# A change to a kernel

A Trainium2 kernel in raw Bass. Each change is traced through the code before it is run; then its result is given, and at the end why.

## The inputs

The reference program's inputs, by name, type and shape:

~~~text
x: float32 [8, 128, 512]
ctx_4096: float32 [8, 128, 512]
mask_1x1xSxS2_bk0: bool [1, 1, 128, 128]
mask_Bx1x4096_ff1: float32 [8, 1, 512]
g_xattn: float32 [2]
g_ffn: float32 [2]
L0_xattn_Wq: float32 [512, 4096]
L0_xattn_Wk: float32 [512, 1024]
L0_xattn_Wv: float32 [512, 1024]
L0_xattn_Wo: float32 [4096, 512]
L0_ffn_W_base: float32 [512, 512]
L0_ffn_b_base: float32 [512]
L0_ffn_lora_A: float32 [16, 8, 512]
L0_ffn_lora_B: float32 [16, 512, 8]
L0_ffn_router_W: float32 [16, 512]
L0_ffn_router_b: float32 [16]
L0_ffn_domain_prior: float32 [16]
L0_ffn_active: int32 [4]
L1_xattn_Wq: float32 [64, 128]
L1_xattn_bq: float32 [64]
L1_xattn_Wk: float32 [64, 128]
L1_xattn_bk: float32 [64]
L1_xattn_Wv: float32 [64, 128]
L1_xattn_bv: float32 [64]
L1_xattn_Wo: float32 [128, 64]
L1_xattn_bo: float32 [128]
L1_ffn_W_gate: float32 [512, 8]
L1_ffn_b_gate: float32 [8]
L1_ffn_W_e: float32 [8, 512, 512]
L1_ffn_b_e: float32 [8, 512]
~~~

## The kernel

This version passes the check below. Parts that the changes do not touch are left out, as marked.

~~~python
from contextlib import ExitStack
import concourse.bass as bass
from concourse import mybir
F32 = mybir.dt.float32
F32R = mybir.dt.float32r
U8 = mybir.dt.uint8
I32 = mybir.dt.int32
U32 = mybir.dt.uint32
ALU = mybir.AluOpType
ACT = mybir.ActivationFunctionType
AX = mybir.AxisListType
P = 128
B = 8
D = 512
KT = D // P
# ... lines 16 to 25 left out
E1 = H1 * DH
VA = E1 + H1
PATCH = D // P
EX = 8
# ... lines 30 to 36 stand in the diff
HG = H1 // 2
PARTS = 3 * HG * DH
MASKED = 2818572288.0
def flamingo_gated_two_layers(nc, x, ctx, ctx_t, mask_tq, mask_b, g_xattn, g_ffn, wq0, wk0, wv0, wo0,
# ... lines 41 to 43 left out
    with ExitStack() as stack:
# ... lines 45 to 49 left out
        place = [base]
        def sb(name, shape, dt=F32):
            size = 4
            for n in shape[1:]:
                size *= n
            if dt is U8:
                size //= 4
            at = place[0]
            place[0] = at + (size + 31) // 32 * 32
            assert place[0] <= base + ARENA, (name, place[0] - base)
            return nc.alloc_sbuf_tensor_at(name, shape, dt, offset=at)
        def over(name, shape):
            at = place[0]
            raw = sb(name, shape)
            place[0] = at
            return raw
        X = sb("X", [P, B, D])
# ... lines 67 to 72 left out
        ident = sb("ident", [P, P])
# ... lines 74 to 106 left out
        diag = sb("diag", [P, HG + 1])
        wo1g = sb("wo1g", [P, P])
# ... lines 109 to 111 left out
        at_1 = place[0]
# ... lines 113 to 137 left out
        place[0] = at_1
# ... lines 139 to 161 left out
        place[0] = at_1
        w_raw = [sb(f"w_raw{e}", [P, KT, D]) for e in range(EX)]
        place[0] = at_1
        y_in = over("y_in", [P, B, TOP, D])
        w_lo = sb("w_lo", [P, EX, KT, D], F32R)
        at_w_hi = place[0]
        w_hi = sb("w_hi", [P, EX, KT, D], F32R)
        r_d = sb("r_d", [P, 3, D])
# ... lines 170 to 204 left out
        place[0] = at_h
        gx_hi = sb("gx_hi", [P, 2, KT, P], F32R)
        place[0] = at_h2
        gx_lo = sb("gx_lo", [P, 2, KT, P], F32R)
        place[0] = at_xt
        rows_in = sb("rows_in", [P, 3, D])
        hot = sb("hot", [P, B * TOP, P], F32R)
        tile_hot = sb("tile_hot", [P, B * TOP, NC], F32R)
        be_b = sb("be_b", [P, EX, D])
# ... lines 214 to 235 stand in the diff
        o_inv = sb("o_inv", [P, 2, PATCH * H1])
        o_n = sb("o_n", [P, 2, PATCH * E1])
        assert place[0] <= at_1 + 24 * KT * D
        place[0] = at_xt
        k_blk = sb("k_blk", [P, 2, 2, PATCH, HG, P], F32R)
        assert place[0] <= at_xt + 8 * KT * N
        ps = stack.enter_context(nc.psum_tensor("ps", [P, 8, 512], F32))
# ... lines 243 to 264 left out
        hc_ok, keep_ok, pen_ok, pen_raw = sem("hc_ok"), sem("keep_ok"), sem("pen_ok"), sem("pen_raw")
# ... lines 266 to 270 left out
        wo1_ok, ot_mm, ot_ev = sem("wo1_ok"), sem("ot_mm"), sem("ot_ev")
        pt_mm, pt_ok, pv2_mm, oi_ok, on_ok = sem("pt_mm"), sem("pt_ok"), sem("pv2_mm"), sem("oi_ok"), sem("on_ok")
        gelu_ok, c2_mm, om_ok, x3_ok = sem("gelu_ok"), sem("c2_mm"), sem("om_ok"), sem("x3_ok")
        we_in = [sem(f"we_in{e}") for e in range(EX)]
# ... lines 275 to 281 left out
        weh_ok, wel_ok, gate_mm, sel_ok, rank_ok = (sem("weh_ok"), sem("wel_ok"), sem("gate_mm"),
                                                           sem("sel_ok"), sem("rank_ok"))
        y2_mm, td_ok, r_ok, x4_ok, out_done = sem("y2_mm"), sem("td_ok"), sem("r_ok"), sem("x4_ok"), sem("out_done")
        PAD = 2 * H1 * VN + E1 + H1
        PADS = 9
        N_SMALL, N_LATE = 10, 10
# ... lines 288 to 296 stand in the diff
            return t.unsqueeze(1).to_broadcast([t.shape[0], n, t.shape[-1]])
        def start_counts(engine, semaphores):
# ... lines 299 to 302 left out
        def _(sp):
# ... lines 304 to 312 left out
            def load_x(k):
                sp.dma_start(X[:, 2 * k:2 * k + 2, :], x[2 * k:2 * k + 2].rearrange("b t d -> t b d")).then_inc(x_in[k], 16)
# ... lines 315 to 354 left out
            for b in range(B):
                sp.dma_start(mask_bb[:, b, :], mask_b[b, 0:1, :].to_broadcast([P, D])).then_inc(maskb_in, 16)
            sp.dma_start(mask_8[:, :], mask_b.rearrange("b o d -> (b o) d")).then_inc(pen_raw, 16)
            def load_expert(e):
                sp.dma_start(w_raw[e][:, :, :], we[e].rearrange("(k p) n -> p k n", p=P)).then_inc(we_in[e], 16)
            def stack(b):
# ... lines 361 to 371 left out
                if b == 0:
                    sp.wait_ge(pen_ok, CREDIT + 3)
# ... lines 374 to 384 left out
            for b in range(2, B):
                sp.wait_ge(vc_mm, CREDIT + b - 1)
                load_ctx(b, b % 2)
                if b == 2:
                    sp.dma_start(o_t[E1:P, :, :], mask_b.rearrange("b o d -> o b d").to_broadcast([P - E1, B, D])).then_inc(pen_raw, 16)
                stack(b)
                if b - 2 < FIRST:
                    load_expert(b - 2)
            for g in range(2):
                sp.wait_ge(k3_in[g], 48 * B)
                sp.wait_ge(q3_in[g], 48 * B)
# ... lines 396 to 408 stand in the diff
            def tiles_up_to(n):
                few = (n + 1) * N // P
                return [sp.value_load(real_i[0:1, 3 * n + j:3 * n + j + 1], min_val=16 * ((few - j + 2) // 3), max_val=16 * ((NT - j + 2) // 3))
# ... lines 412 to 422 left out
            for b in range(B):
                sp.wait_ge(x4_ok, CREDIT + b + 1)
                sp.dma_start(out[b], X[:, b, :]).then_inc(out_done, 16)
            for j in range(3):
                sp.wait_ge(y_out[j], 16 * ((NT - j + 2) // 3))
            sp.wait_ge(out_done, 16 * B)
        @block.gpsimd
        def _(gp):
            start_counts(gp, (ones_ok, eps_ok, rstd_ok, wkl_ok, wvl_ok, wql_ok, wo_lo_ok, rope_ok, wbl_ok, x2_ok, kz_ok,
# ... lines 432 to 436 left out
            gp.wait_ge(ones_ok, CREDIT + 3)
            def row_scale(n, b, j):
                gp.wait_ge(aggr_ok, CREDIT + B * n + b + 1)
                nc.gpsimd.tensor_tensor(var_eps[:, j:j + 1], mean_var[:, j, 1:2], ln_eps[:, :], ALU.add).then_inc(eps_ok, 1)
                nc.gpsimd.tensor_copy(mean[:, bass.ds(b, 1)], mean_var[:, j, 0:1])
                gp.wait_ge(eps_ok, CREDIT + B * n + b + 1)
                nc.gpsimd.tensor_tensor(rstd[:, bass.ds(b, 1)], var_eps[:, j:j + 1], minus_half[:, 0:1], ALU.pow).then_inc(rstd_ok, 1)
            def lo_part(dst, raw, hi, done):
                nc.gpsimd.tensor_tensor(dst, raw, hi.bitcast(F32), ALU.subtract).then_inc(done, 1)
            def wk_split(g):
                gp.wait_ge(wkh_ok, CREDIT + g + 1)
                lo_part(wk_lo[:, :, :], wk_raw[:, :, :], wk_hi[:, :, :], wkl_ok)
            def wv_split(p):
                gp.wait_ge(wvh_ok, CREDIT + p + 1)
                lo_part(wv_lo[:, :, :], wv_raw[:, :, :], wv_hi[:, :, :], wvl_ok)
            def wq_split(g, k):
                gp.wait_ge(wqh_ok, CREDIT + KT * g + k + 1)
                lo_part(wq_lo[:, k, :], wq_raw[:, k, :], wq_hi[:, k, :], wql_ok)
            def wo_split(g, k):
                gp.wait_ge(wo_hi_ok, CREDIT + G * g + k + 1)
                lo_part(wo_lo[:, k, :], wo_raw[:, k, :], wo_hi[:, k, :], wo_lo_ok)
            def rope_sum(g, r):
                gp.wait_ge(rot_ok, CREDIT + 10 * g + r + 1)
# ... lines 460 to 464 left out
                nc.gpsimd.tensor_tensor(dst, rot_a[:, r % 2, :], rot_b[:, r % 2, :], ALU.add).then_inc(rope_ok, 1)
            def group(g, p, odd, last=False):
# ... lines 467 to 470 left out
                if last:
                    for b in range(B):
                        row_scale(1, b, b % 2)
                        gp.wait_ge(wbh_ok, CREDIT + min(b, KT) + 1)
# ... lines 475 to 503 left out
            def ones_columns():
                gp.wait_ge(va_ok, CREDIT + PADS)
# ... lines 506 to 508 left out
            def mixed(b, j):
                gp.wait_ge(tb_ok, CREDIT + b + 1)
                nc.gpsimd.tensor_tensor(X[:, b, :], X[:, b, :], t_b[:, j, :], ALU.add).then_inc(x2_ok, 1)
            def remainder(b):
                gp.wait_ge(qkh_ok, CREDIT + b + 1)
                lo_part(qk_lo[:, :], qk_raw[:, :], qk_hi[:, :], qkl_ok)
            def keys(b, first=0, end=H1):
                for u in range(first, end):
                    patch, g = divmod(u, 2)
                    if u < 2:
                        gp.wait_ge(k3_in[g], 48 * b + 48)
                    if b >= 2:
                        gp.wait_ge(s2_mm, CREDIT + H1 * (b - 2) + u + 1)
                    nc.gpsimd.tensor_tensor(k_blk[0:PARTS, b % 2, g, patch, :, :], bcast(k3[0:PARTS, g, patch * P:(patch + 1) * P].bitcast(F32), HG),
                                            diag[0:PARTS, 0:HG].unsqueeze(2).to_broadcast([PARTS, HG, P]), ALU.mult).then_inc(kb_ok, 1)
            gp.wait_ge(late_in, 16 * N_LATE)
            mixed(0, 0)
            for b in range(1, B):
# ... lines 527 to 534 left out
                if b == B - 3:
                    keys(0, KT, H1)
                if b == B - 2:
# ... lines 538 to 562 stand in the diff
                nc.gpsimd.indirect_dma_start(rows_in[:, i % 3, :], None, h_rows[:, :],
                                             bass.IndirectOffsetOnAxis(gather_i[:, i:i + 1], 0)).then_inc(rows_ok[i % 3], 16)
            def put_rows(i):
                gp.wait_ge(r_ok, CREDIT + i + 1)
                nc.gpsimd.indirect_dma_start(y_rows[:, :], bass.IndirectOffsetOnAxis(scatter_i[:, i:i + 1], 0),
                                             r_d[:, i % 3, :], None).then_inc(y_out[i % 3], 16)
            gp.wait_ge(hrow_out, 16 * B)
# ... lines 570 to 581 stand in the diff
            small = [
                (ident[:, :], c_ident), (cos[:, :], c_cos), (sin[:, :], c_sin), (mask8[:, :], mask_tq),
                (gates[:, 0:2], g_xattn.unsqueeze(0).to_broadcast([P, 2])),
# ... lines 585 to 590 left out
            assert len(small) == N_SMALL
            for dst, src in small:
                ac.dma_start(dst, src).then_inc(consts_in, 16)
            start_counts(ac, (ot_ev, gates_ok, hth_ok, cth_ok, wkh_ok, wvh_ok, wqh_ok, wo_hi_ok, v_ok, th_ok, ex_ok, ah_ok, wbh_ok,
                              lge_ok, zt_ok, qkh_ok, p_ok, pt_ok, gelu_ok, weh_ok, r_ok, gh_ok, tri_ok))
            def hi_part(dst, raw, done):
                nc.scalar.activation(dst, raw, ACT.Copy).then_inc(done, 1)
            def wk_split(g):
                ac.wait_ge(wk_in, 16 * g + 16)
                hi_part(wk_hi[:, :, :], wk_raw[:, :, :], wkh_ok)
            def wv_split(p):
                ac.wait_ge(wv_in, 16 * p + 16)
                hi_part(wv_hi[:, :, :], wv_raw[:, :, :], wvh_ok)
# ... lines 604 to 612 left out
            def values(p, t, bank=0):
                ac.wait_ge(vp_mm, CREDIT + 4 * p + t + 1)
                nc.scalar.activation(v_ones[:, 2 * t:2 * t + 2, :, 0:P], ps[:, bank + t % 2, :].rearrange("p (b s n) -> p b s n", b=2, s=2),
                                     ACT.Copy, scale=tanh_g[:, 0:1]).then_inc(v_ok, 1)
# ... lines 617 to 621 left out
            def row_hi_first(b):
                ac.wait_ge(ht_mm, CREDIT + b + 1)
                nc.scalar.activation(xt_hi[:, :, b * P:(b + 1) * P], heads(ps[:, 4 + b % 2, :]), ACT.Copy).then_inc(hth_ok, 1)
# ... lines 625 to 647 left out
            def group(g, p, odd, last=False, first=False):
# ... lines 649 to 661 left out
                for b in range(B):
# ... lines 663 to 668 left out
                    nc.scalar.activation(at_hi[:, b % 2, :], ps[:, 6, :], ACT.Copy).then_inc(ah_ok, 1)
# ... lines 670 to 683 left out
            def row_hi(b, j):
# ... lines 685 to 687 left out
                nc.scalar.activation(ht_hi[:, j, :], ps[:, j, :], ACT.Copy).then_inc(hth_ok, 1)
# ... lines 689 to 695 left out
            def round_qk(b):
                ac.wait_ge(qk_ev, CREDIT + b + 1)
                if b >= 1:
                    for g in range(2):
                        ac.wait_ge(k3_in[g], 48 * b)
                    ac.wait_ge(q3_in[1 - b % 2], 48 * (b + b % 2))
                hi_part(qk_hi[:, :], qk_raw[:, :], qkh_ok)
            def zeros(b):
# ... lines 704 to 706 left out
                for n in range(2 * b, min(2 * b + 2, PADS)):
                    part = v_pad[:, n * size:(n + 1) * size].rearrange("p (c n) -> p c n", n=size // 5)
                    nc.scalar.activation(part, bcast(ident[:, 0:size // 5], 5), ACT.Copy, scale=0.0).then_inc(va_ok, 1)
            def mix(b, j, more):
                if more and b >= 1:
# ... lines 712 to 715 left out
                nc.scalar.activation(z_wt[:, j, :], ps[:, 6, 0:P], ACT.Copy).then_inc(zt_ok, 1)
            for b in range(B):
                if b == B - 3:
                    round_qk(0)
                if b == B - 1:
                    round_qk(1)
                mix(b, b % 2, b < B - 1)
                zeros(b)
            def turned(b, u):
                ac.wait_ge(pt_mm, CREDIT + 8 * b + u + 1)
                ac.wait_ge(pv2_mm, CREDIT + 8 * b + u - 1)
                nc.scalar.activation(p_t[:, u % 2, :], ps[:, 4 + u % 2, :], ACT.Copy).then_inc(pt_ok, 1)
# ... lines 728 to 733 stand in the diff
                    ac.wait_ge(pt_mm, CREDIT + 8 * b + u - 1)
                    nc.scalar.activation(p_w[:, u % 2, :], s_sub[:, u % 2, :], ACT.Exp, scale=INV_SQRT_DH).then_inc(p_ok, 1)
                    if u >= 1:
# ... lines 737 to 756 stand in the diff
            gelu(0)
            turned(B - 1, H1 - 1)
            for b in range(1, B - 1):
# ... lines 760 to 767 stand in the diff
                if b >= 1:
# ... lines 769 to 781 stand in the diff
                nc.scalar.activation(gx_hi[:, i % 2, :, :], heads(ps[:, i % 2, :]), ACT.Copy).then_inc(gh_ok, 1)
            def relu(i):
# ... lines 784 to 786 left out
                nc.scalar.activation(r_d[:, i % 3, :], ps[:, 4 + i % 4, :], ACT.Relu, scale=1.0 / TOP).then_inc(r_ok, 1)
            rows_hi(0)
            for i in range(NT):
                if i + 1 < NT:
# ... lines 791 to 793 left out
        def _(ve):
            start_counts(ve, (wo1_ok, ctl_ok, prep_v, cap_ok, stat_ok, aggr_ok, h_ok, htl_ok, rot_ok, e_ok, rec_ok, at_ok, al_ok,
                              x1_ok, bbg_ok, lg_ok, lgm_ok, lgs_ok, lgi_ok, al2_ok, zw_ok, tb_ok, hc_ok, keep_ok, pen_ok, qk_ev,
                              cv_ok, mx_ok, sb_ok, oi_ok, on_ok, x3_ok, sel_ok, rank_ok, td_ok, x4_ok, real_ok, wel_v,
                              slot_ok, hot_ok, glo_ok, y0_ok))
            def row_stats(n, b, j, ready, before=0):
                ve.wait_ge(ready, 16 if n == 0 else CREDIT + before + b + 1)
                nc.vector.bn_stats(stats[:, j, :], X[:, b, :]).then_inc(stat_ok, 1)
# ... lines 802 to 822 left out
            nc.vector.tensor_scalar(prior_e[:, :], prior_b[:, :], 1e-12, None, ALU.add).then_inc(prep_v, 1)
# ... lines 824 to 830 left out
            for k in range(4):
                nc.vector.scalar_tensor_tensor(count[:, k + 1, :], iota[:, :], active_f[:, k:k + 1], count[:, k, :],
                                               ALU.is_equal, ALU.add).then_inc(prep_v, 1)
                ve.wait_ge(prep_v, CREDIT + step + k + 1)
            step += 4
            nc.vector.tensor_scalar(absent[:, :], count[:, 4, :], 0.5, BIG, ALU.is_gt, ALU.mult).then_inc(prep_v, 1)
# ... lines 837 to 874 left out
            nc.vector.tensor_tensor(route_1[:, :], log_prior[:, :], rb[:, :], ALU.add).then_inc(prep_v, 1)
            ve.wait_ge(prep_v, CREDIT + step + 2)
            nc.vector.tensor_scalar(absent2[:, :], absent[:, :], -BIG, None, ALU.add).then_inc(prep_v, 1)
            ve.wait_ge(prep_v, CREDIT + step + 3)
            nc.vector.tensor_tensor(route_bias[:, :], route_1[:, :], absent2[:, :], ALU.add).then_inc(prep_v, 1)
# ... lines 880 to 882 left out
            nc.vector.scalar_tensor_tensor(cap[:, :], maskf[:, :], BIG, cap[:, :], ALU.mult, ALU.add).then_inc(cap_ok, 1)
# ... lines 884 to 891 left out
            def mixed(b, j):
                ve.wait_ge(y_mm, CREDIT + b + 1)
                ve.wait_ge(x2_ok, CREDIT + b - 1)
                nc.vector.scalar_tensor_tensor(t_b[:, j, :], ps[:, 4 + j, :], tanh_g[:, 2:3], bbg[:, :], ALU.mult, ALU.add).then_inc(tb_ok, 1)
            def mix(b, j, first=False, last=False):
                ve.wait_ge(z_mm, CREDIT + b + 1)
                nc.vector.tensor_tensor(lg[:, j, :], ps[:, 2 + j, P:ZR], route_bias[:, :], ALU.add).then_inc(lg_ok, 1)
                ve.wait_ge(lg_ok, CREDIT + b + 1)
                nc.vector.tensor_reduce(lg_max[:, j:j + 1], lg[:, j, :], AX.X, ALU.max, negate=True).then_inc(lgm_ok, 1)
# ... lines 901 to 903 left out
                nc.vector.tensor_tensor_reduce(out=lg_n[:, j, :], in0=lg_e[:, j, :], in1=count[:, 4, :], scale=1.0, scalar=0.0,
                                               op0=ALU.mult, op1=ALU.add, accum_out=lg_sum[:, j:j + 1]).then_inc(lgs_ok, 1)
# ... lines 906 to 917 left out
            def group(g, last=False):
# ... lines 919 to 937 left out
                def add(b):
                    ve.wait_ge(wo_mm, CREDIT + B * g + b + 1)
                    nc.vector.tensor_tensor(X[:, b, :], ps[:, 7, :], X[:, b, :], ALU.add).then_inc(x1_ok, 1)
# ... lines 941 to 978 left out
            def kept(b, j):
                nc.vector.tensor_scalar(keep[:, j, :], mask_bb[:, b, :], 0.0, diag[:, HG:HG + 1], ALU.is_gt, ALU.max).then_inc(keep_ok, 1)
            def evict(b, j, bank=0):
                ve.wait_ge(qk_mm, CREDIT + b + 1)
                ve.wait_ge(qkl_ok, CREDIT + b)
                ve.wait_ge(keep_ok, CREDIT + b + 1)
                nc.vector.scalar_tensor_tensor(qk_raw[:, :], ps[:, bank, :], bqk[:, 0:1], keep[:, j, :], ALU.add, ALU.mult).then_inc(qk_ev, 1)
            def values(b, j):
                ve.wait_ge(vc_mm, CREDIT + b + 1)
                blocks = v_pad[:, j * H1 * VN:j * H1 * VN + H1 * (VN + DH)].rearrange("p (n c) -> p n c", c=VN + DH)
                nc.vector.tensor_tensor(blocks[:, :, 0:VN].rearrange("p n (a w) -> p n a w", w=VA)[:, :, :, 0:DH],
                                        ps[:, 1, 0:PATCH * E1].rearrange("p (a h d) -> p h a d", a=PATCH, h=H1),
                                        bv1_b[:, :].rearrange("p (h d) -> p h d", h=H1).unsqueeze(2).to_broadcast([P, H1, PATCH, DH]),
                                        ALU.add).then_inc(cv_ok, 1)
            def row_max(b, u):
                ve.wait_ge(s2_mm, CREDIT + 8 * b + u + 1)
                nc.vector.tensor_reduce(s_max[:, u % 2, :], heads(ps[:, 2 + u % 2, :]), AX.X, ALU.max).then_inc(mx_ok, 1)
# ... lines 996 to 1000 left out
            def over_sums(b, j):
                o = ps[:, 6 + j, 0:VN].rearrange("p (a w) -> p a w", w=VA)
                ve.wait_ge(pv2_mm, CREDIT + 8 * b + 8)
                nc.vector.reciprocal(o_inv[:, j, :].rearrange("p (a h) -> p a h", a=PATCH), o[:, :, E1:VA]).then_inc(oi_ok, 1)
                ve.wait_ge(oi_ok, CREDIT + b + 1)
                nc.vector.tensor_tensor(o_n[:, j, :].rearrange("p (a h d) -> p a h d", a=PATCH, h=H1),
                                        o[:, :, 0:E1].rearrange("p a (h d) -> p a h d", h=H1),
                                        o_inv[:, j, :].rearrange("p (a h) -> p a h", a=PATCH).unsqueeze(3).to_broadcast([P, PATCH, H1, DH]),
                                        ALU.mult).then_inc(on_ok, 1)
            def batch(b, j, first=False, more=True, last=False):
                for u in range(H1):
                    row_max(b, u)
                    less_max(b, u)
                    if u == 0 and more:
# ... lines 1015 to 1027 stand in the diff
            mix(1, 1)
            for b in range(2, B):
                mix(b, b % 2, last=b == B - 1)
                row_stats(2, b - 2, b % 2, x2_ok)
                if b == 3:
                    nc.vector.memset(wo1g[E1:P, :], 0.0).then_inc(wo1_ok, 1)
                    ve.wait_ge(wo1_ok, CREDIT + 1)
                    nc.vector.tensor_scalar(wo1g[0:E1 + 1, :], wo1[:, :], tanh_g[0:E1 + 1, 1:2], None, ALU.mult).then_inc(wo1_ok, 1)
                    nc.vector.memset(q3[PARTS:PARTS + 1, :, :, :].bitcast(F32), 1.0).then_inc(pen_ok, 1)
                    ve.wait_ge(pen_raw, 16)
                    nc.vector.tensor_scalar(mask_8[:, :], mask_8[:, :], 0.0, MASKED, ALU.is_gt, ALU.mult).then_inc(pen_ok, 1)
                    ve.wait_ge(pen_ok, CREDIT + 2)
# ... lines 1040 to 1045 stand in the diff
                if b == B - 4:
                    evict(0, 0, 7)
                    rows(1, 1, p_w)
                    kept(1, 1)
# ... lines 1050 to 1054 left out
            batch(0, 0, first=True)
            for b in range(1, B):
                batch(b, b % 2, more=b + 2 < B, last=b == B - 1)
# ... lines 1058 to 1071 stand in the diff
                if b >= 4:
                    ve.wait_ge(ht_mm, CREDIT + 2 * B + b - 3)
# ... lines 1074 to 1080 stand in the diff
            attended(1, 1)
            for b in range(2, B):
# ... lines 1083 to 1086 left out
            def choose(half):
# ... lines 1088 to 1090 left out
                nc.vector.tensor_tensor(gl[:, at, :], ps[:, 6 + half, 0:4 * EX].rearrange("p (b e) -> p b e", b=4),
                                        bcast(bg[:, :], 4), ALU.add).then_inc(rank_ok, 1)
# ... lines 1093 to 1096 left out
                nc.vector.tensor_tensor(rank_a[:, at, :, :], other, mine, ALU.is_gt).then_inc(rank_ok, 1)
# ... lines 1098 to 1101 left out
                nc.vector.tensor_tensor(rank_a[:, at, :, :], rank_a[:, at, :, :], rank_b[:, at, :, :], ALU.add).then_inc(rank_ok, 1)
                ve.wait_ge(rank_ok, done + 5)
                nc.vector.tensor_reduce(rank[:, at, :], rank_a[:, at, :, :], AX.X, ALU.add).then_inc(rank_ok, 1)
# ... lines 1105 to 1109 left out
            nc.vector.tensor_reduce(n_e[:, :], ps[:, 0, 0:64].rearrange("p (b e) -> p e b", b=B), AX.X, ALU.add).then_inc(slot_ok, 1)
            ve.wait_ge(slot_ok, CREDIT + 1)
            filled = rank_a[:, 0, :, :]
            nc.vector.tensor_tensor(filled, n_e[:, :].unsqueeze(2).to_broadcast([P, EX, EX]),
                                    bounds[:, 0:EX].unsqueeze(1).to_broadcast([P, EX, EX]), ALU.is_gt).then_inc(slot_ok, 1)
            ve.wait_ge(slot_ok, CREDIT + 2)
            nc.vector.tensor_reduce(t_e[:, :], filled, AX.X, ALU.add).then_inc(slot_ok, 1)
# ... lines 1117 to 1120 left out
            nc.vector.tensor_reduce(t_before[:, :], earlier, AX.X, ALU.add).then_inc(slot_ok, 1)
            ve.wait_ge(slot_ok, CREDIT + 5)
            ve.wait_ge(rank_mm, CREDIT + 2)
            nc.vector.scalar_tensor_tensor(slot[:, :, :], bcast(t_before[:, :], B), float(P),
                                           ps[:, 2, 0:64].rearrange("p (b e) -> p b e", b=B), ALU.mult, ALU.add).then_inc(slot_ok, 1)
# ... lines 1126 to 1129 left out
            nc.vector.tensor_reduce(both[:, :], slot[:, :, :], AX.X, ALU.add).then_inc(slot_ok, 1)
            nc.vector.tensor_reduce(by_expert[:, 1, :], slot[:, :, :], AX.X, ALU.max).then_inc(slot_ok, 1)
# ... lines 1132 to 1138 left out
            nc.vector.tensor_reduce(above[:, :], reached, AX.X, ALU.add).then_inc(slot_ok, 1)
            ve.wait_ge(slot_ok, CREDIT + 12)
            nc.vector.scalar_tensor_tensor(slot_lo[:, :], above[:, :], -float(P), slot2[:, :], ALU.mult, ALU.add).then_inc(slot_ok, 1)
# ... lines 1142 to 1150 left out
            nc.vector.tensor_scalar(second[:, :], ps[:, 3, 128:128 + NC], N + 0.5, -float(N), ALU.is_gt, ALU.mult).then_inc(slot_ok, 1)
            nc.vector.tensor_scalar(padding[:, :], ps[:, 3, 128:128 + NC], 0.5, None, ALU.is_lt).then_inc(slot_ok, 1)
            nc.vector.tensor_scalar(listed[:, :], ps[:, 3, 128:128 + NC], -1.0, None, ALU.add).then_inc(slot_ok, 1)
            ve.wait_ge(slot_ok, CREDIT + 17)
            nc.vector.tensor_tensor(row_of[:, :], listed[:, :], second[:, :], ALU.add).then_inc(slot_ok, 1)
# ... lines 1156 to 1158 left out
            nc.vector.tensor_tensor(t_upto[:, :], t_before[:, :], t_e[:, :], ALU.add).then_inc(slot_ok, 1)
            ve.wait_ge(slot_ok, CREDIT + 20)
            nc.vector.tensor_tensor(scatter_i[:, :], padding[:, :], listed[:, :], ALU.add).then_inc(slot_ok, 1)
# ... lines 1162 to 1165 left out
            nc.vector.tensor_reduce(of_tile[:, :], passed, AX.X, ALU.add).then_inc(slot_ok, 1)
# ... lines 1167 to 1171 left out
            nc.vector.tensor_reduce(real_f[:, :, :], real[:, :, :].rearrange("p k (n j) -> p k j n", j=3), AX.X, ALU.add).then_inc(real_ok, 1)
# ... lines 1173 to 1179 left out
                                        ALU.subtract).then_inc(glo_ok, 1)
            def biased(i):
                e = ve.value_load(of_tile_i[0:1, i:i + 1], min_val=0, max_val=EX - 1)
# ... lines 1183 to 1201 stand in the diff
            for b in range(B):
                ve.wait_ge(y_ok[b // 2], 32)
                ve.wait_ge(y0_ok, CREDIT + b + 1)
                nc.vector.scalar_tensor_tensor(X[:, b, :], y_in[:, b, 1, :], tanh_g[:, 3:4], X[:, b, :], ALU.mult, ALU.add).then_inc(x4_ok, 1)
        @block.tensor
        def _(pe):
            start_counts(pe, (ot_mm, prep_mm, ht_mm, kp_mm, vp_mm, qp_mm, yb_mm, s_mm, pv_mm, at_mm, wo_mm, z_mm, zt_mm, y_mm, qk_mm, vc_mm, s2_mm,
                              pt_mm, pv2_mm, c2_mm, gate_mm, rank_mm, list_mm, tr_mm, y2_mm))
            def product(dst, pairs, start=True, stop=True):
                n = len(pairs)
                for k, (w_hi, w_lo, x_hi, x_lo) in enumerate(pairs):
                    nc.tensor.matmul(dst, w_hi, x_hi, start=start and k == 0, stop=False)
                    nc.tensor.matmul(dst, w_hi, x_lo, start=False, stop=False)
                    last = nc.tensor.matmul(dst, w_lo, x_hi, start=False, stop=stop and k == n - 1)
                return last
            def turn_rows(n, b, j, bank, rows=h):
                pe.wait_ge(h_ok, CREDIT + B * n + b + 1)
                pe.wait_ge(htl_ok, CREDIT + B * n + b - 1)
                for k in range(KT):
                    last = nc.tensor.transpose(ps[:, bank, k * P:(k + 1) * P], rows[:, j, k * P:(k + 1) * P], ident[:, :])
                last.then_inc(ht_mm, 1)
            def key_tile(g, half, first=0, end=KT):
# ... lines 1224 to 1373 left out
            def lora(b, j):
                pe.wait_ge(zw_ok, CREDIT + b + 1)
                pe.wait_ge(zt_ok, CREDIT + b)
                nc.tensor.transpose(ps[:, 6, 0:P], z_w[:, j, :], ident[:, :]).then_inc(zt_mm, 1)
# ... lines 1378 to 1411 left out
            def turn(b, u):
                pe.wait_ge(p_ok, CREDIT + 8 * b + u + 1)
                pe.wait_ge(pt_ok, CREDIT + 8 * b + u - 1)
                for n in range(4):
                    last = nc.tensor.transpose(ps[:, 4 + u % 2, n * P:(n + 1) * P], p_w[:, u % 2, n * P:(n + 1) * P], ident[:, :])
                last.then_inc(pt_mm, 1)
            def weighted(b, j, u):
                patch, grp = divmod(u, 2)
                if u == 0:
                    pe.wait_ge(cv_ok, CREDIT + b + 1)
                    pe.wait_ge(ot_ev, CREDIT + b - 1)
# ... lines 1423 to 1427 left out
                                            start=head == 0, stop=head == H1 - 1)
                last.then_inc(pv2_mm, 1)
# ... lines 1430 to 1437 stand in the diff
                    if u + 2 < H1:
                        scores(b, j, u + 2)
                    elif not last:
                        scores(b + 1, 1 - j, u + 2 - H1)
                    if more and u == 1:
# ... lines 1443 to 1448 left out
                    elif not first:
# ... lines 1450 to 1452 left out
                    elif not first:
                        weighted(b - 1, 1 - j, H1 - 2 + u)
                    if u == 4 and not first:
# ... lines 1456 to 1459 left out
            batch(0, 0, first=True)
            for b in range(1, B):
                batch(b, b % 2, more=b + 2 < B, last=b == B - 1)
            turn(B - 1, H1 - 1)
# ... lines 1464 to 1475 stand in the diff
                pe.wait_ge(hth_ok, CREDIT + 2 * B + b - 1)
                for k in range(KT):
                    last = nc.tensor.transpose(ps[:, b % 2, k * P:(k + 1) * P], rows[:, b % 2, k * P:(k + 1) * P], ident[:, :])
                last.then_inc(ht_mm, 1)
            def gate(b):
                pe.wait_ge(hth_ok, CREDIT + 2 * B + b + 1)
                for k in range(KT):
                    last = nc.tensor.matmul(ps[0:EX, 4 + b % 2, 0:P], wg[:, k, :], xt[:, k, b * P:(b + 1) * P],
                                            start=k == 0, stop=k == KT - 1)
# ... lines 1485 to 1491 stand in the diff
            output(0, 0)
            output(1, 1)
# ... lines 1494 to 1519 left out
            def turn_in(i):
                pe.wait_ge(rows_ok[i % 3], 16 * (i // 3) + 16)
                pe.wait_ge(glo_ok, CREDIT + i - 1)
                for k in range(KT):
# ... lines 1524 to 1536 stand in the diff
                    by_v, by_p = parts_done(i)
                    pe.wait_ge(wel_ok, CREDIT + by_p)
                    if by_v:
                        pe.wait_ge(wel_v, CREDIT + by_v)
                pe.wait_ge(glo_ok, CREDIT + i + 1)
                pe.wait_ge(r_ok, CREDIT + i - 3)
                product(ps[:, 4 + i % 4, :], [(gx_hi[:, i % 2, k, :], gx_lo[:, i % 2, k, :], w_hi[:, bass.ds(e, 1), k, :],
                                               w_lo[:, bass.ds(e, 1), k, :]) for k in range(KT)]).then_inc(y2_mm, 1)
            turn_in(0)
            pe.wait_ge(slot_ok, CREDIT + 25)
            for i in range(NT):
                if i + 1 < NT:
                    turn_in(i + 1)
                expert(i)
def _constants():
# ... lines 1552 to 1557 left out
    diag = np.zeros((P, HG + 1), np.float32)
# ... lines 1559 to 1565 left out
        np.broadcast_to(np.arange(NC), (P, NC))], axis=1).astype(np.float32)
# ... lines 1567 to 1603 left out
~~~

## The check

Each version is built for the chip and then run in the instruction-level simulator with its race detector on. The run must end, and the outputs must be finite and agree with the reference within bounds. A version can fail by a data race, a semaphore race, a deadlock, NaN or inf, wrong values, a read of memory that it has not written, or a refusal by the build. The simulator fills memory that was never written with NaN and refuses most reads of bytes that still belong to an earlier tile.

## Change 1, to the kernel above

~~~diff
--- before.py
+++ after.py
@@ -30,7 +30,7 @@
 TOP = 2
 NT = (TOP * N + EX * (P - 1)) // P
 NC = NT + 1
-FIRST = 4
+FIRST = 2
 VN = PATCH * VA
 CREDIT = 4
 INV_SQRT_DH = float(1.0 / DH**0.5)
@@ -214,22 +214,24 @@
         assert place[0] <= at_xt + 8 * KT * N
         place[0] = at_1 + 24 * KT * D + 7680
         q3 = sb("q3", [P, 2, 2, D], F32R)
+        assert place[0] <= at_w_hi
+        place[0] = at_w_hi + 8 * KT * D
         k3 = sb("k3", [P, 2, D], F32R)
         qk_hi = sb("qk_hi", [P, D], F32R)
         keep = sb("keep", [P, 2, D])
+        mask_8 = over("mask_8", [B, D])
         p_w = sb("p_w", [P, 2, D])
         v_pad = sb("v_pad", [P, 2 * H1 * VN + E1 + H1])
-        at_late = place[0] = max(place[0], at_w_hi + 16 * KT * D)
+        assert place[0] >= at_w_hi + 24 * KT * D
         mask_bb = sb("mask_bb", [P, B, D])
-        mask_8 = over("mask_8", [B, D])
-        o_t = sb("o_t", [P, B, D])
         ctx_s = sb("ctx_s", [P, 2, D])
         assert place[0] <= at_h2
         place[0] = at_h2
         pen = sb("pen", [B, PATCH, HG, P])
         qk_raw = sb("qk_raw", [P, D])
         qk_lo = sb("qk_lo", [P, D], F32R)
-        place[0] = at_1 + 16 * KT * D
+        place[0] = at_1 + 8 * KT * D
+        o_t = sb("o_t", [P, B, D])
         s_max = sb("s_max", [P, 2, 4])
         s_sub = sb("s_sub", [P, 2, D])
         p_t = sb("p_t", [P, 2, D])
@@ -288,9 +290,11 @@
         LAST = KV - 1
         PAIRS = KV // 2
         HALF = N // 2
-        BY_VECTOR = (0, 1, 5, 6)
-        def masks_done(b):
-            return sum(n <= b for n in BY_VECTOR), sum(n <= b for n in range(B) if n not in BY_VECTOR)
+        BY_VECTOR = 2
+        OUT_BANK = (2, 3, 6, 2, 3, 2, 3, 2)
+        HI_ORDER = (0, 1, 4, 5, 6, 7, 2, 3)
+        def hi_count(n):
+            return CREDIT + KT * HI_ORDER.index(n // KT) + n % KT + 1
         def heads(t):
             return t.rearrange("p (a c) -> p a c", a=4)
         def bcast(t, n):
@@ -396,13 +400,16 @@
             sp.dma_start(route[:, :], c_route[:, P:]).then_inc(route_in, 16)
             sp.dma_start(tri_raw[:, :], c_route[:, 0:P]).then_inc(route_in, 16)
             sp.wait_ge(ot_mm, CREDIT + B)
-            for e in range(FIRST, EX):
+            for e in range(KT, EX):
                 load_expert(e)
             def keep_rows(b):
                 sp.wait_ge(h_ok, CREDIT + 2 * B + b + 1)
                 sp.dma_start(h_rows[b * P:(b + 1) * P, :], (h if b % 4 < 2 else h2)[:, b % 2, :]).then_inc(hrow_out, 16)
             for b in range(B):
                 keep_rows(b)
+            sp.wait_ge(c2_mm, CREDIT + B)
+            for e in range(FIRST, KT):
+                load_expert(e)
             sp.wait_ge(gate_mm, CREDIT + B)
             sp.dma_start(be_b[:, :, :], be.unsqueeze(0).to_broadcast([P, EX, D])).then_inc(be_in, 16)
             yv = y_rows[0:TOP * N].rearrange("(k b p) d -> p b k d", k=TOP, b=B)
@@ -538,25 +545,32 @@
                     remainder(1)
             row_scale(2, B - 2, 0)
             row_scale(2, B - 1, 1)
+            def expert_lo(n):
+                e, k = divmod(n, KT)
+                gp.wait_ge(weh_ok, hi_count(n))
+                lo_part(w_lo[:, e, k, :], w_raw[e][:, k, :], w_hi[:, e, k, :], wel_ok)
+            def kept(b, j):
+                nc.gpsimd.tensor_scalar(keep[:, j, :], mask_bb[:, b, :], 0.0, diag[:, HG:HG + 1], ALU.is_gt, ALU.max).then_inc(keep_ok, 1)
             for b in range(1, B):
+                if b + 1 < B:
+                    kept(b + 1, 1 - b % 2)
                 keys(b)
                 if b + 1 < B:
                     remainder(b + 1)
-            def expert_lo(e, k):
-                gp.wait_ge(weh_ok, CREDIT + 4 * e + k + 1)
-                lo_part(w_lo[:, e, k, :], w_raw[e][:, k, :], w_hi[:, e, k, :], wel_ok)
+            for n in range(FIRST * KT):
+                expert_lo(n)
             def masked(b):
                 gp.wait_ge(gelu_ok, CREDIT + b + 1)
                 nc.gpsimd.tensor_tensor(o_t[0:E1, b, :], o_t[0:E1, b, :], mask_bb[0:E1, b, :], ALU.mult).then_inc(om_ok, 1)
-            for b in range(2, 5):
+            for b in range(BY_VECTOR, 4):
                 masked(b)
             nc.gpsimd.memset(ones_r[:, :].bitcast(F32), 1.0).then_inc(kz_ok, 1)
             for b in range(B):
                 row_scale(3, b, b % 2)
-                if b == 1:
-                    masked(B - 1)
+                if b < 4:
+                    masked(4 + b)
                 elif b < B - 1:
-                    expert_lo(*divmod(b - min(b, 1), KT))
+                    expert_lo(4 * KT + b - 4)
             def fetch_rows(i):
                 if i >= 3:
                     gp.wait_ge(tr_mm, CREDIT + i - 2)
@@ -570,12 +584,13 @@
             gp.wait_ge(slot_ok, CREDIT + 19)
             for i in range(3):
                 fetch_rows(i)
+            fetch_rows(3)
             gp.wait_ge(slot_ok, CREDIT + 22)
             for i in range(NT):
-                if i + 3 < NT:
-                    fetch_rows(i + 3)
-                if i < EX - 1:
-                    expert_lo(*divmod(4 * KT + 2 * i + 1, KT))
+                if i + 4 < NT:
+                    fetch_rows(i + 4)
+                if i < EX - 2:
+                    expert_lo(5 * KT + 2 * i)
                 put_rows(i)
         @block.scalar
         def _(ac):
@@ -728,6 +743,11 @@
             def out_turned(b, j):
                 ac.wait_ge(ot_mm, CREDIT + b + 1)
                 nc.scalar.activation(o_t[0:E1, b, :], ps[0:E1, 6 + j, :], ACT.Copy).then_inc(ot_ev, 1)
+            def expert_hi(n):
+                e, k = divmod(n, KT)
+                if k == 0:
+                    ac.wait_ge(we_in[e], 16)
+                hi_part(w_hi[:, e, k, :], w_raw[e][:, k, :], weh_ok)
             def batch(b, j, first=False, more=True):
                 for u in range(H1):
                     ac.wait_ge(sb_ok, CREDIT + 8 * b + u + 1)
@@ -737,20 +757,18 @@
                         turned(b, u - 1)
                     elif not first:
                         turned(b - 1, H1 - 1)
-                    if u == 4 and not first:
+                    if more and u == 4:
+                        round_qk(b + 2)
+                    if u == 5 and not first:
                         out_turned(b - 1, 1 - j)
-                    if more and u == 3:
-                        round_qk(b + 2)
+                    if b >= B - FIRST and u % 2 == 0:
+                        expert_hi(KT * (b - B + FIRST) + u // 2)
             batch(0, 0, first=True)
             for b in range(1, B):
                 batch(b, b % 2, more=b + 2 < B)
-            def expert_hi(e, k):
-                if k == 0:
-                    ac.wait_ge(we_in[e], 16)
-                hi_part(w_hi[:, e, k, :], w_raw[e][:, k, :], weh_ok)
             def gate_row(b):
                 ac.wait_ge(ot_mm, CREDIT + B + b + 1)
-                nc.scalar.activation(r_d[0:EX, b // 4, b % 4 * P:(b % 4 + 1) * P], ps[0:EX, 4 + b % 2, 0:P], ACT.Copy).then_inc(ot_ev, 1)
+                nc.scalar.activation(r_d[0:EX, 1 + b // 4, b % 4 * P:(b % 4 + 1) * P], ps[0:EX, 4 + b % 2, 0:P], ACT.Copy).then_inc(ot_ev, 1)
             def gelu(b):
                 nc.scalar.activation(o_t[0:E1, b, :], o_t[0:E1, b, :], ACT.Gelu).then_inc(gelu_ok, 1)
             ac.wait_ge(ot_ev, CREDIT + B - 1)
@@ -760,8 +778,6 @@
                 gelu(b)
             ac.wait_ge(ot_mm, CREDIT + B)
             nc.scalar.activation(o_t[0:E1, B - 1, :], ps[0:E1, 7, :], ACT.Gelu).then_inc(gelu_ok, 1)
-            for n in range(6):
-                expert_hi(n // KT, n % KT)
             for b in range(B):
                 ac.wait_ge(ht_mm, CREDIT + 2 * B + b + 1)
                 nc.scalar.activation(xt[:, :, b * P:(b + 1) * P], heads(ps[:, b % 2, :]), ACT.Copy).then_inc(hth_ok, 1)
@@ -769,13 +785,13 @@
                     gate_row(b - 1)
                 if b == B - 1:
                     gate_row(b)
-                for n in range(6 + b + min(b, 2), 7 + b + min(b + 1, 2)):
-                    expert_hi(n // KT, n % KT)
+                expert_hi(KT * HI_ORDER[FIRST + b // KT] + b % KT)
             ac.wait_ge(route_in, 32)
             nc.scalar.activation(tri[:, :], tri_raw[:, :], ACT.Copy).then_inc(tri_ok, 1)
             ac.wait_ge(c2_mm, CREDIT + B)
-            for n in range(4 * KT, EX * KT):
-                expert_hi(n // KT, n % KT)
+            for e in HI_ORDER[4:]:
+                for k in range(KT):
+                    expert_hi(KT * e + k)
             def rows_hi(i):
                 ac.wait_ge(tr_mm, CREDIT + i + 1)
                 ac.wait_ge(y2_mm, CREDIT + i - 1)
@@ -1015,13 +1031,11 @@
                         if first is None or not first:
                             ve.wait_ge(qk_mm, CREDIT + b + 1)
                         rows(b + 2, j, h)
-                    if u == 1 and more:
-                        kept(b + 2, j)
                     if first and u in (1, 2):
                         row_stats(2, B - 3 + u, (B - 3 + u) % 2, x2_ok)
-                    if u == 2 and not first:
+                    if u == 3 and not first:
                         over_sums(b - 1, 1 - j)
-                    if u == 3 and more:
+                    if u == 4 and more:
                         evict(b + 2, j)
                     if u == 6 and not last:
                         values(b + 1, 1 - j)
@@ -1040,6 +1054,7 @@
                     nc.vector.tensor_scalar(pen[:, :, :, :], mask_8[:, :].rearrange("b (a k) -> b a k", a=PATCH).unsqueeze(2).to_broadcast([B, PATCH, HG, P]),
                                             -MASKED, None, ALU.add).then_inc(pen_ok, 1)
                 if b == B - 5:
+                    ve.wait_ge(pen_ok, CREDIT + 3)
                     ve.wait_ge(maskb_in, 16 * B)
                     rows(0, 0, p_w)
                     kept(0, 0)
@@ -1058,14 +1073,12 @@
             def masked(b):
                 ve.wait_ge(gelu_ok, CREDIT + b + 1)
                 nc.vector.tensor_tensor(o_t[0:E1, b, :], o_t[0:E1, b, :], mask_bb[0:E1, b, :], ALU.mult).then_inc(keep_ok, 1)
-            masked(0)
-            masked(1)
+            for b in range(BY_VECTOR):
+                masked(b)
             over_sums(B - 1, 1)
-            masked(5)
-            masked(6)
             def attended(b, j):
                 ve.wait_ge(c2_mm, CREDIT + b + 1)
-                nc.vector.tensor_tensor(X[:, b, :], ps[:, 2 + j, :], X[:, b, :], ALU.add).then_inc(x3_ok, 1)
+                nc.vector.tensor_tensor(X[:, b, :], ps[:, OUT_BANK[b], :], X[:, b, :], ALU.add).then_inc(x3_ok, 1)
                 row_stats(3, b, j, x3_ok)
             def final_rows(b, j):
                 ve.wait_ge(rstd_ok, CREDIT + B * 3 + b + 1)
@@ -1074,7 +1087,7 @@
                     ve.wait_ge(hrow_out, 16 * 4)
                 normalise(b, j, h_ok, h if b % 4 < 2 else h2)
             def expert_lo(n):
-                ve.wait_ge(weh_ok, CREDIT + n + 1)
+                ve.wait_ge(weh_ok, hi_count(n))
                 e, k = divmod(n, KT)
                 nc.vector.tensor_tensor(w_lo[:, e, k, :], w_raw[e][:, k, :], w_hi[:, e, k, :].bitcast(F32), ALU.subtract).then_inc(wel_v, 1)
             attended(0, 0)
@@ -1183,19 +1196,19 @@
                 ve.wait_ge(y2_mm, CREDIT + i + 1)
                 bank = ps[:, 4 + i % 4, :]
                 nc.vector.tensor_tensor(bank, bank, be_b[:, bass.ds(e, 1), :], ALU.add).then_inc(td_ok, 1)
-            for n in range(6, 12):
+            for n in range(2 * KT, 4 * KT - 2):
                 expert_lo(n)
             rows_lo(0)
-            for n in range(12, 16):
+            for n in range(4 * KT - 2, 4 * KT):
                 expert_lo(n)
             for i in range(NT):
                 if i + 1 < NT:
                     rows_lo(i + 1)
                 biased(i)
-                if i < EX - 1:
-                    expert_lo(4 * KT + 2 * i)
-                if i == EX - 3 or i == EX - 2:
-                    expert_lo(4 * KT + i + 9)
+                if i == 0:
+                    expert_lo(5 * KT - 1)
+                if i < EX - 2:
+                    expert_lo(5 * KT + 2 * i + 1)
             for b in range(B):
                 ve.wait_ge(yl_ok[b // 4], 32)
                 nc.vector.scalar_tensor_tensor(X[:, b, :], y_in[:, b, 0, :], tanh_g[:, 3:4], X[:, b, :], ALU.mult, ALU.add).then_inc(y0_ok, 1)
@@ -1430,8 +1443,7 @@
             def turn_out(b, j):
                 pe.wait_ge(on_ok, CREDIT + b + 1)
                 for a in range(PATCH):
-                    last = nc.tensor.matmul(ps[0:E1, 6 + j, a * P:(a + 1) * P], o_n[:, j, a * E1:(a + 1) * E1], ident[:, :],
-                                            start=True, stop=True)
+                    last = nc.tensor.transpose(ps[0:E1, 6 + j, a * P:(a + 1) * P], o_n[:, j, a * E1:(a + 1) * E1], ident[:, :])
                 last.then_inc(ot_mm, 1)
             def batch(b, j, first=False, more=True, last=False):
                 for u in range(H1):
@@ -1464,12 +1476,15 @@
             weighted(B - 1, 1, H1 - 2)
             weighted(B - 1, 1, H1 - 1)
             def output(b, j):
-                by_v, by_p = masks_done(b)
-                pe.wait_ge(keep_ok, CREDIT + B + by_v)
-                if by_p:
-                    pe.wait_ge(om_ok, CREDIT + by_p)
-                pe.wait_ge(x3_ok, CREDIT + b - 1)
-                nc.tensor.matmul(ps[:, 2 + j, :], wo1g[:, :], o_t[:, b, :], start=True, stop=True).then_inc(c2_mm, 1)
+                if b < BY_VECTOR:
+                    pe.wait_ge(keep_ok, CREDIT + B + b + 1)
+                else:
+                    pe.wait_ge(om_ok, CREDIT + b - BY_VECTOR + 1)
+                if b == 2:
+                    pe.wait_ge(ot_ev, CREDIT + B - 1)
+                elif b >= 3:
+                    pe.wait_ge(x3_ok, CREDIT + (b - 2 if b < 5 else b - 1))
+                nc.tensor.matmul(ps[:, OUT_BANK[b], :], wo1g[:, :], o_t[:, b, :], start=True, stop=True).then_inc(c2_mm, 1)
             def turn_last(b):
                 rows = h if b % 4 < 2 else h2
                 pe.wait_ge(h_ok, CREDIT + 2 * B + b + 1)
@@ -1485,7 +1500,7 @@
                 last.then_inc(ot_mm, 1)
             def gate_columns(b):
                 pe.wait_ge(ot_ev, CREDIT + B - 1 + b + 1)
-                nc.tensor.transpose(ps[:, 6 + b // 4, b % 4 * EX:(b % 4 + 1) * EX], r_d[0:EX, b // 4, b % 4 * P:(b % 4 + 1) * P],
+                nc.tensor.transpose(ps[:, 6 + b // 4, b % 4 * EX:(b % 4 + 1) * EX], r_d[0:EX, 1 + b // 4, b % 4 * P:(b % 4 + 1) * P],
                                     ident[0:EX, 0:EX]).then_inc(gate_mm, 1)
             pe.wait_ge(wo1_ok, CREDIT + 2)
             pe.wait_ge(pen_raw, 32)
@@ -1524,13 +1539,11 @@
                     last = nc.tensor.transpose(ps[:, i % 2, k * P:(k + 1) * P], rows_in[:, i % 3, k * P:(k + 1) * P], ident[:, :])
                 last.then_inc(tr_mm, 1)
             def parts_done(i):
-                if i == 0:
-                    return 0, KT
+                if i < 2:
+                    return 0, 2 * KT
                 if i < 4:
-                    return 2 + (i - 1) * KT, 6
-                if i < EX - 1:
-                    return 10 + 2 * (i - 3), 6 + 2 * (i - 3)
-                return 19, 13
+                    return (i - 1) * KT, 2 * KT
+                return 2 * KT + (1, 3, 5, 7)[i - 4], 2 * KT + (3, 5, 7, 9)[i - 4]
             def expert(i):
                 e = pe.value_load(of_tile_i[0:1, i:i + 1], min_val=0, max_val=EX - 1)
                 if i < EX:
~~~

### Trace

1. The hunks in order:
 - FIRST 4→2.
 - Layout: `q3` stays; `k3`…`v_pad` start at `at_w_hi + 8 * KT * D`; `mask_8` overlays `p_w`; `o_t` moves to `at_1 + 8 * KT * D`.
 - New BY_VECTOR, OUT_BANK, HI_ORDER, `hi_count`.
 - SP: experts 4..7 after `ot_mm`, 2..3 after `c2_mm`.
 - GpSimd: `kept(2..7)` on `keep_ok`, `expert_lo(0..7)`, `masked(2..7)`, `fetch_rows` one earlier.
 - ScalarE: `expert_hi` inside batches 6 and 7, `round_qk` at u=4, `out_turned` at u=5, gate rows in `r_d` slots 1 and 2.
 - VectorE: `kept` removed from the batches, `over_sums` at u=3, `evict` at u=4, a `pen_ok` wait, `masked(0..1)`, `attended` through OUT_BANK, a new `expert_lo` order.
 - PE: `turn_out` as transpose, new waits in `output`, `gate_columns` slot, `parts_done`.

2. Space. KT*D = 2048, so an expert is 8192 bytes. PARTS < 128 and PADS = 9 with a factor of 5 fit DH = 8: E1 = 64, VA = 72, VN = 288, PAD = 4680. Relative to at_1: `q3` is 56832..65024, under at_w_hi = 65536. Relative to at_w_hi: `k3` 16384..20480, `qk_hi` to 22528, `keep` to 26624, `p_w` to 30720, `v_pad` (18720 bytes) to 49440. The assert wants at least 49152 and holds. `mask_bb` runs to 65824 and `ctx_s` to 69920, which is 135456 from at_1, against 135168 before. at_h2 is not printed. `r_d` is 131072..137216, and `gx_lo` at at_h2 is live beside all three `r_d` slots, which puts at_h2 at or past 137216. The assert holds.

3. Does `o_t` still fit under its neighbours? It takes 16384..32768 of at_1, so `s_max` begins at 32768, its old address. The bound `at_1 + 24 * KT * D` sees no growth.

4. Who overwrites `o_t`? `w_raw[2]` and `w_raw[3]` share its bytes, and their load follows `sp.wait_ge(c2_mm, CREDIT + B)`: every `output` matmul has read it. `w_raw[4..7]` share `s_sub`, `o_n` and `q3`; `ot_mm` at CREDIT+8 means `turn_out(7)` is complete, and matmuls complete in order per the Trainium skill's TensorE page. Closed.

5. `w_hi` against late buffers. `w_hi[0..1]` is 0..16384 of at_w_hi, now free of `k3`, so batches 6 and 7 may write it. `w_hi[4..5]` covers `v_pad`; ScalarE writes it after `ht_mm` 2B+b+1, behind all `weighted`. `w_hi[6..7]` covers the `v_pad` tail and `mask_bb`; it follows `ac.wait_ge(c2_mm, CREDIT + B)`, which needs every `masked`. `w_hi[2..3]` comes last.

6. Does `mask_bb` collide with gate rows? Its tail reaches 288 bytes into `r_d[:, 0]`. Gate rows now use slots 1 and 2, and `relu(0)` comes long after `c2_mm`. Closed.

7. `mask_8` over `p_w`: VectorE at b=3 makes `pen` (third `pen_ok`), then the added `ve.wait_ge(pen_ok, CREDIT + 3)` precedes `rows(0, 0, p_w)`. Closed. Earlier-phase tiles at these addresses, and SP's waits before the mask loads, are left out; nothing printed shows an overlap in time.

8. `keep_ok` now has two incrementing engines. Could `kept(2)` satisfy `evict(1)`'s wait for CREDIT+2? GpSimd reaches `kept(2)` after `remainder(1)`, which waits `qkh_ok` CREDIT+2, from `round_qk(1)`, from `qk_ev` 2, from `evict(1)`. So `evict(1)` has finished. For `kept(4)` into slot 0, the reader `evict(2)` is ordered by `remainder(2)` in the first trip. The same chain carries the `maskb_in` wait to GpSimd. VectorE's `masked(0)` follows `evict(7)`, which saw CREDIT+8, so PE's CREDIT+9 is unambiguous.

9. Does `evict(b+2)` at u=4 deadlock on GpSimd? It needs `kept(b+2)`, behind `keys(b)` and `remainder(b+1)`. Those need `s2_mm` of batch b-2 and `evict(b+1)` from batch b-1. In batch 0, GpSimd also needs `row_stats(2, 6)` and `(2, 7)`, issued at u=1 and 2. `round_qk` at u=4 follows `sb_ok` of u=4, which VectorE signals before `evict`. No cycle.

10. `over_sums` at u=3 needs `pv2_mm` from PE's u=1; `out_turned` at u=5 follows it. `weighted(b)` waits `ot_ev` CREDIT+b-1, supplied by batch b-1. The transpose takes a [128, 64] input with a 128-wide identity and gives [64, 128] fp32, equal to the former product with identity.

11. Output banks. Output(3) in bank 2 needs attended(0): x3 1, given by b-2. Output(4) in bank 3 needs x3 2, given. Output(5) needs attended(3): 4 = b-1. Output(6) needs 5 and output(7) needs 6, both given. Output(2) in bank 6 waits `ot_ev` CREDIT+7, that is `out_turned(6)`. `gate_columns(0)` also writes bank 6; it hangs on `gate_row(0)` and so on VectorE's `final_rows(0)`. The exact PE and VectorE loop order is left out, but no printed line places it before `attended(2)`.

12. `om_ok`: `masked(2)`, `(3)` then `(4..7)` count 1..6; output(b) waits b-1. `masked(7)` sits after `row_scale(3, 3)`, which needs attended(3), which needs only `masked(3)`. No loop.

13. Expert counts. ScalarE issues 0, 1 in the batches, 4, 5 in the row loop, then 6, 7, 2, 3: exactly HI_ORDER. GpSimd's lows are 0..7, 16..18, 20, 22, …, 30, total 17. VectorE's are 8..15, 19, 21, 23, …, 31, total 15. All 32 are covered once. `parts_done`: i=2 wants V 4 (8..11); i=4 wants V 9 (19) and P 11 (18); i=5 wants V 11 (21, 23) and P 13 (20, 22); i=7 wants 15 and 17. VectorE gives 11 after `biased(1)`, before expert(5). GpSimd gives 13 before `put_rows(1)`.

14. `fetch_rows(3)` waits `tr_mm` CREDIT+1, so slot 0 and `rows_ok[0]` are already consumed. `fetch_rows(i + 4)` waits for `turn_in(i+1)`, behind expert(i-1) on PE. At i=5 that is expert(4), needing P 11, met. Closed.

15. New operands: `nc.gpsimd.tensor_scalar` on `mask_bb`, `keep` and a `diag` column touches SBUF only, all fp32, with `diag` behind `late_in`. Nothing forbidden shows.

16. The counts, banks and overlays agree. The riskiest new access is GpSimd's `kept` on the shared `keep_ok`, closed by `remainder(1)`'s `qkh_ok` wait. The remaining doubt is earlier tiles under the moved `o_t`, `mask_bb` and `v_pad`. The forecast is a pass.

Verdict before the run: it passes the check (chance of passing: 75 in 100).

### Result

The version passed the check. It also gave the right result on a Trainium2 chip.

## Why change 1 passed

A near version failed with a data race:

~~~text
RaceCondition: Single-core race (core 0)
WRITE(r_d_148) without proper synchronization with prior op READ(mask_bb_192) which is Pool instruction #358, but this WRITE is only synchronized with Pool instructions through #349.
Prior Instruction I-1201 :  PL TensorTensor wait:S[gelu_ok]>=12 out=[dt.float32@o_t_197_set+3584:[[4096, 64], [1, 512]]] in=[dt.float32@o_t_197_set+3584:[[4096, 64], [1, 512]], dt.float32@mask_bb_192_set+3584:[[4096, 64], [1, 512]]] op=AluOpType.mult  update:S[om_ok]++1
[cut]
~~~

From that version to this one:

~~~diff
--- before.py
+++ after.py
@@ -769,5 +769,5 @@
             def gate_row(b):
                 ac.wait_ge(ot_mm, CREDIT + B + b + 1)
-                nc.scalar.activation(r_d[0:EX, b // 4, b % 4 * P:(b % 4 + 1) * P], ps[0:EX, 4 + b % 2, 0:P], ACT.Copy).then_inc(ot_ev, 1)
+                nc.scalar.activation(r_d[0:EX, 1 + b // 4, b % 4 * P:(b % 4 + 1) * P], ps[0:EX, 4 + b % 2, 0:P], ACT.Copy).then_inc(ot_ev, 1)
             def gelu(b):
                 nc.scalar.activation(o_t[0:E1, b, :], o_t[0:E1, b, :], ACT.Gelu).then_inc(gelu_ok, 1)
@@ -1501,5 +1501,5 @@
             def gate_columns(b):
                 pe.wait_ge(ot_ev, CREDIT + B - 1 + b + 1)
-                nc.tensor.transpose(ps[:, 6 + b // 4, b % 4 * EX:(b % 4 + 1) * EX], r_d[0:EX, b // 4, b % 4 * P:(b % 4 + 1) * P],
+                nc.tensor.transpose(ps[:, 6 + b // 4, b % 4 * EX:(b % 4 + 1) * EX], r_d[0:EX, 1 + b // 4, b % 4 * P:(b % 4 + 1) * P],
                                     ident[0:EX, 0:EX]).then_inc(gate_mm, 1)
             pe.wait_ge(wo1_ok, CREDIT + 2)
~~~

The easiest break is the new place of `mask_bb`. It now starts 49440 bytes past `at_w_hi` and ends at 65824. `r_d` starts at 65536, so the end of batch 7's row shares 288 bytes with `r_d[:, 0]`.

The near version still wrote `r_d[0:EX, b // 4, ...]`. Its message names that overlap: Pool #358 reads `mask_bb` at element 3584 = 7·512 after `gelu_ok` 12 = CREDIT + 8, which is `masked(7)`. The message does not name the writer. It is likely `gate_row(0)`, whose 512 bytes include the 288. That row is synchronized with Pool only through #349. By the printed order this is likely the last instruction of `row_scale(3, 1)`, nine before `masked(7)`. No printed wait orders `gate_row(0)` after `masked(7)`.

With `1 + b // 4` on both the write and the `gate_columns` read, gate rows start at 67584, past the mask. Slot 0 is first written by `relu(0)`, after `ac.wait_ge(c2_mm, CREDIT + B)`. `output(7)` raises that last `c2_mm` only after `om_ok` CREDIT + 6, so `masked(7)` is done.

In the kernel before the change the `b // 4` lines were clear of the mask by layout: `mask_bb` ended at 49152. The deciding rule, that a write to shared bytes needs an ordered prior read, comes from the message.

The trace in hindsight. The forecast was right. Step 6 decided it: 65824 − 65536 = 288 bytes, slots 1 and 2, and `relu(0)` behind `c2_mm`. Its account is short on one point: `ctx_s` (65824..69920) covers all of slot 1 and 288 bytes of slot 2, and the step does not test it. The run raised no race there.

Step 16 ranks `kept` on `keep_ok` as the "riskiest new access"; the near run failed instead at the overlap of step 6.

The recounts hold: 17 and 15 low parts, `om_ok` 1..6, the x3 waits 1, 2, 4, 5, 6.

Steps 7 and 11 say that they rested on left-out lines. Step 15's "`diag` behind `late_in`" rests on a load list that is not printed. The pass settles for this version the open doubts over earlier tiles under the moved buffers, and over `attended(2)` against `gate_columns` in bank 6.

To carry over. When a change slides a buffer so that its tail overlaps another tile by a few hundred bytes, find the first writer of exactly those bytes and check that its waits reach the last reader, here `masked(7)`.
